# A change to a kernel

A Trainium2 kernel in raw Bass. Each change is traced through the code before it is run; then its result is given, and at the end why.

## The inputs

The reference program's inputs, by name, type and shape:

~~~text
L0_attn_a_hidden_states: float32 [8, 256, 256]
L0_attn_a_wq: float32 [256, 256]
L0_attn_a_wk: float32 [256, 256]
L0_attn_a_wv: float32 [256, 256]
L0_attn_a_wo: float32 [256, 256]
L0_attn_a_bern_u: float32 [1, 16]
L0_attn_b_wq: float32 [256, 3072]
L0_attn_b_wkv_a: float32 [256, 128]
L0_attn_b_wkv_b: float32 [64, 4096]
L0_attn_b_wo: float32 [2048, 256]
L0_attn_b_kv_norm_scale: float32 [64]
L0_ffn_W_gate: float32 [16, 256]
L0_ffn_W_qkv: float32 [768, 256]
~~~

## The kernel

This version passes the check below. Parts that the changes do not touch are left out, as marked.

~~~python
import itertools
from contextlib import ExitStack
import concourse.bass as bass
from concourse import mybir
B, T, D, H = 8, 256, 256, 16
P = 128
NT = T // P
NC = D // P
HD = D // H
NOPE, ROPE, VD, LORA = 128, 64, 128, 64
QH = NOPE + ROPE
SB, RB = T // 10, T // 2
# ... lines 13 to 41 left out
W_ABS = LORA + ROPE
# ... lines 43 to 49 left out
def hybrid_layers_kernel(nc, x_in, a_wT, a_woT, a_u, f_wT, b_wqn, b_wqp, b_wkT, b_wvT, b_wo, b_wkva,
# ... lines 51 to 57 left out
    with ctx:
        def sb(name, shape, dt=f32, stack=ctx):
            return stack.enter_context(nc.sbuf_tensor(name, shape, dt))
        def sem(name):
            return ctx.enter_context(nc.semaphore(name))
# ... lines 63 to 74 left out
        xn = sb("xn", [P, NT, D])
# ... lines 76 to 87 left out
        inv_sum = sb("inv_sum", [P, 4, NT])
        weights = sb("weights", [P, 12 * 3 * P])
        oT = sb("oT", [P, 2, T])
# ... lines 91 to 97 stand in the diff
        ident = cst[:, C_ID:C_ID + P]
        probs = weights[:, 0:4 * 3 * P].rearrange("p (h k) -> p h k", h=4)
        probsT = weights[:, 4 * 3 * P:].rearrange("p (h q) -> p h q", h=8)
        ps = [ctx.enter_context(nc.psum_tensor(f"bank{i}", [P, 512], f32)) for i in range(8)]
        ps_s, ps_t, ps_o, ps_a, ps_b = ps[0:3], ps[3:5], ps[5], ps[6], ps[7]
# ... lines 103 to 105 left out
        s_const = sem("constants_loaded")
        s_x0, s_x = sem("first_x_loaded"), sem("x_loaded")
        s_wk, s_wq, s_wf, s_id = sem("a_keys_loaded"), sem("a_queries_values_loaded"), sem("f_loaded"), sem("identity_loaded")
        s_w = sem("small_weights_loaded")
        s_fill = sem("pool_fills_done")
        s_dfill = sem("dve_fills_done")
        s_arena = sem("arena_initialised")
        s_split, s_fsplit = sem("a_weights_split"), sem("f_weights_split")
# ... lines 114 to 120 stand in the diff
            per = dict(stats=4, rstd=2, xn=1, xT=1, x_hi=1, x_lo=1, x_done=1, **own)
            return dict(kind=kind, per=per, past=0, **{n: sem(f"{layer}_{n}") for n in per})
        sa = signals("attn_a", "a", **TURNED, hT=3, q_ps=1, qr_ps=1, q_rot1=1, q_rot2=1, q_f=1, k_ps=1, kr_ps=1,
                     k_rot1=1, k_rot2=1, k_f=1, k_hi=1, k_lo=1, k_put=32, k_got0=48, k_got1=48, q_last=2, tok_ps=1, e_tok=1, e_ps=1,
                     e_dve=11, e_exp=3, v_ps=1, v_big=1, v_small=1, b_ps=1, v_done=1, rep=2, s_ps=H, maxed=H,
                     clamped=2, sT_ps=H, exp=H, guard=10, yT_ps=1, yT=1, wo_ps=NT, guarded=8)
        sf = [signals("ffn", "f", **TURNED, q_ps=1, kg_ps=2, k_sel=3, k48=3, kT_ps=1, k_stack=1, v_ps=1, v_sel=2,
                      gate=11, gate_exp=1, s_ps=STEPS, maxed=STEPS, sT_ps=STEPS, exp=STEPS, causal=STEPS)]
# ... lines 129 to 135 stand in the diff
        def wait_apart(eng, signal, value):
            eng.wait_ge(signal, value)
        def wait_since(eng, s, name, b, n):
# ... lines 139 to 145 left out
        def halves(p):
            return p[:, :].rearrange("p (t d) -> p t d", t=2)
        scope_a, scope_b, scope_c = ExitStack(), ExitStack(), ExitStack()
# ... lines 149 to 156 left out
        scope_a.close()
        sb("room_of_wb_hi", [P, NC, W_COLS], f32, scope_c)
        st_wo = sb("st_wo", [P, H, D], f32, scope_c)
# ... lines 160 to 170 stand in the diff
            for shape in shapes:
                n = 1
                for k in shape:
                    n *= k
                v, names = arena[:, lo:lo + n], "abcd"[:len(shape)]
                if len(shape) > 1:
                    v = v.rearrange(f"p ({' '.join(names)}) -> p {' '.join(names)}",
                                    **{k: m for k, m in zip(names[1:], shape[1:])})
                views.append(v)
                lo += n
            assert lo <= ARENA
            return views
        (nm, nm_row, rot1, rot2, krot1, krot2, q_f, k_f, psT, v_big, v_blk, e_row, e_s, q_bd, e_tok, b_row, yT, guard_t,
         guard_z, inf_m, hT, st_f) = cut(
# ... lines 185 to 187 left out
        st_a, = cut((NC, A_COLS))
        pT = [weights[:, i * 512:(i + 1) * 512] for i in range(9)]
        def room(lo):
            _, nm, nm_row, lg, g_s, g_d, g_e, g_eq, g_hot, g_hotv, g_pick, kv_sh, pT_more = cut(
                (lo,), (2, 2 * OCT), (2, 2, P), (NT, H), (NT, 4), (NT, H), (NT, H), (NT, H), (NT, H), (NT, H), (NT, D),
                (NT, HD), (N_PT - 9, 512))
            return dict(nm=nm, nm_row=nm_row, gate_room=(lg, g_s, g_d, g_e, g_eq, g_hot, g_hotv, g_pick, kv_sh),
                        pT=pT + [pT_more[:, i, :] for i in range(N_PT - 9)])
        sa.update(nm=nm, nm_row=nm_row)
# ... lines 197 to 206 stand in the diff
        def pe_columns(w, c, x):
            return w[:, c, W_PE:W_COLS].rearrange("p (g x j f) -> p x g j f", x=2, j=4, f=ROPE // 2)[:, x]
        X, AW, FW, WB = (x_hi, x_lo), (a_hi, a_lo), (f_hi, f_lo), (wb_hi, wb_lo)
        def cols(pair, lo, n):
            return tuple((lambda c, w=w: w[:, c, lo:lo + n]) for w in pair)
        def mm3(out_ap, lhs, rhs, stop=True):
            (lh, ll), (rh, rl) = lhs, rhs
            steps = [(l, r, c) for c in range(NC) for l, r in ((lh, rh), (lh, rl), (ll, rh))]
            for i, (l, r, c) in enumerate(steps):
                last = nc.tensor.matmul(out_ap, l(c), r(c), start=i == 0, stop=stop and i == len(steps) - 1)
            return last
        def nm_bank(s, b, o):
            return (ps_o if s is sa or s is sf[0] and (b, o) == (0, 0) else ps_r)[0:2 * OCT, 0:P]
        def dve_stats(s, b):
# ... lines 221 to 223 left out
            else:
                v.wait_ge(*at({"f": sa, "b": sf[0], "g": sm}["g" if s is sf[1] else s["kind"]], "x_done", b, 1))
# ... lines 226 to 236 left out
        def dve_normalize(s, b):
            v = nc.vector
            v.wait_ge(*at(s, "rstd", b, 2))
            if s is not sa and b == 0:
                v.wait_ge(*at(sa if s is sf[0] else sf[0] if s is sm else sm, "xT", B - 1, 1))
# ... lines 242 to 246 left out
            last.then_inc(s["xn"], 1)
        def pe_transpose_x(s, b):
            nc.tensor.wait_ge(*at(s, "xn", b, 1))
# ... lines 250 to 254 left out
        def act_x_hi(s, b):
            nc.scalar.wait_ge(*at(s, "xT", b, 1))
            nc.scalar.activation(x_hi[:, :, 0:T], halves(ps_a), ACT.Copy).then_inc(s["x_hi"], 1)
        def dve_x_lo(s, b):
            nc.vector.wait_ge(*at(s, "x_hi", b, 1))
            nc.vector.tensor_tensor(x_lo[:, :, 0:T], halves(ps_a), x_hi[:, :, 0:T].bitcast(f32),
                                    ALU.subtract).then_inc(s["x_lo"], 1)
# ... lines 262 to 267 left out
        def dve_shift_lo(s, b, o):
# ... lines 269 to 271 left out
            v.tensor_tensor(nm_row[0:2 * OCT, 1, o, :].bitcast(f32r), nm_bank(s, b, o), nm_row[0:2 * OCT, 0, o, :],
                            ALU.subtract).then_inc(s["nm_lo"], 1)
# ... lines 274 to 281 left out
        def sp_put_q(s, b):
            sp = nc.sync
            for o in range(2):
                sp.wait_ge(*(at(sa, f"q_got{o}", B - 1, 48) if s is sf[0] and b == 0 else at(s, f"q_got{o}", b, 0)))
# ... lines 286 to 300 left out
        def act_out_T(s, b, o):
            act = nc.scalar
            act.wait_ge(*at(s, "o_ps", b, o + 1))
            act.wait_ge(*at(s, "r_ps", b, o))
            act.activation(oT[:, :, :].rearrange("p i q -> p (i q)"), ps_o[:, :], ACT.Copy).then_inc(s["oT"], 1)
# ... lines 306 to 309 left out
        def dve_quotients(s, b, o):
            v = nc.vector
            v.wait_ge(*at(s, "r_ps", b, o + 1))
            if o == 0:
                v.wait_ge(*at(s, "yT_ps" if s["kind"] == "a" else "x_done", b, 0))
# ... lines 315 to 317 left out
            for g in range(2):
                lo = (o * OCT + g * G) * HD
                v.tensor_tensor(y[:, :, lo:lo + G * HD].rearrange("p t (j d) -> p t j d", j=G),
                                halves(ps_r)[:, g, :].rearrange("p (t j c) -> p t j c", t=NT, j=G)[:, :, :, 0:HD],
                                recip[:, g, :, :].unsqueeze(3).to_broadcast([P, NT, G, HD]), ALU.mult).then_inc(s["y"], 1)
# ... lines 323 to 361 left out
        def _(sp):
# ... lines 363 to 371 left out
            sp.dma_start(cst16[:, D + P:D + P + 1], a_u).then_inc(s_const, 16)
            for b in range(1, B):
                sp.dma_start(x_all[:, b * NT * D:(b + 1) * NT * D].rearrange("p (t d) -> p t d", t=NT),
# ... lines 375 to 381 stand in the diff
                    sp.wait_ge(*at(sa, f"k_got{o}", b, 0))
                for part, scratch, name in ((k_hi, scr_k[0], "k_hi"), (k_lo, scr_k[1], "k_lo")):
                    sp.wait_ge(*at(sa, name, b, 1))
                    sp.dma_start(scratch.rearrange("(c p) t -> p c t", p=P),
                                 part[:, :, :].bitcast(f32)).then_inc(sa["k_put"], 16)
            def get_k(b, o):
# ... lines 388 to 390 left out
                for row, hl in enumerate((0, 1, 0)):
# ... lines 392 to 412 left out
            def ffn(s, last_layer):
                def store(b):
                    sp.wait_ge(*at(s, "x_done", b, 1))
# ... lines 416 to 445 left out
            def place_rotated(b):
                sp.wait_ge(*at(sm, "qr_out", b, 4))
                wait_since(sp, sm, "scores", b - 2, H)
                for j in range(4):
                    for x in range(2):
                        row = (1 - j % 2) * LORA + x * (ROPE // 2)
                        sp.dma_start(qT[b % 2][row:row + 32, j:H:4, :], q_rope[32 * j:32 * j + 32, :, x, :])\
                            .then_inc(sm["q_got"], 16)
            step_f, step_g, piece = ffn(sf[0], False), ffn(sf[1], True), pieces()
            for s, b, k in steps_af():
                (step_a if s is sa else step_f)(b, k)
                if s is not sa and 3 <= b < B - 1 and k % 2 == 1:
                    if (b, k) == (3, 1):
                        sp.wait_ge(*at(sa, "x_done", B - 1, 1))
                    for into, source in itertools.islice(piece, 1 + (b == 3 and k == 1)):
                        sp.dma_start(into, source).then_inc(s_stage, 16)
# ... lines 462 to 467 stand in the diff
                place_rotated(b)
            for b, k in steps_f():
                step_g(b, k)
            sp.wait_ge(s_out, 16 * B)
        @blk.gpsimd
        def _(pool):
# ... lines 474 to 476 left out
            def residual(s, b, src, ready):
                pool.wait_ge(*ready)
                g.tensor_tensor(x_batch(b), x_batch(b), src, ALU.add).then_inc(s["x_done"], 1)
# ... lines 480 to 488 left out
            def low(b, n):
# ... lines 490 to 492 left out
                g.tensor_tensor(lo[:, :, :], f, hi[:, :, :].bitcast(f32), ALU.subtract).then_inc(sa[n + "_lo"], 1)
            def x_lo_a(b):
                pool.wait_ge(*at(sa, "x_hi", b, 1))
                g.tensor_tensor(x_lo[:, :, :], hT, x_hi[:, :, :].bitcast(f32), ALU.subtract).then_inc(sa["x_lo"], 1)
# ... lines 497 to 499 left out
            def guard(b, o, j):
                pool.wait_ge(*at(sa, "exp", b, o * OCT + (2 * j + 1 if j < G else OCT)))
# ... lines 502 to 526 left out
            def ffn(s):
                def keys_of_f(b):
# ... lines 529 to 533 left out
                    g.tensor_tensor(k48[:, :, HD:2 * HD], kv_sh, k48[:, :, 0:HD].bitcast(f32),
                                    ALU.subtract).then_inc(s["k48"], 1)
                    g.tensor_copy(k48[:, :, 2 * HD:3 * HD], k48[:, :, 0:HD].bitcast(f32)).then_inc(s["k48"], 1)
                def causal(b, k):
                    n = 2 if k % 6 < 4 else 4
                    part = s["pT"][(STEPS * b + k) % N_PT].rearrange("p (h q) -> p h q", h=n)[:, :, 0:P]
                    pool.wait_ge(*at(s, "exp", b, k + 1))
# ... lines 541 to 552 left out
            def step_b(b, par, h):
                if h == 4:
                    wait_apart(pool, *at(sm, "kva", b, 3))
                    g.tensor_scalar(rms[:, :], sq_sum[:, :], 1.0 / LORA, EPS_RMS, ALU.mult, ALU.add)\
                        .then_inc(sm["rms"], 1)
                    pool.wait_ge(*at(sm, "rms", b, 1))
                    g.tensor_tensor(rms[:, :], rms[:, :], expo[:, :], ALU.pow).then_inc(sm["rms"], 1)
                if h == 6:
                    pool.wait_ge(*at(sm, "k_tok", b, 2))
                    g.tensor_copy(kv_tok[par][:, :, W_ABS:], kv_tok[par][:, :, 0:LORA]).then_inc(sm["k_odd"], 1)
                if h - 1 in ROPE_SLOTS:
# ... lines 564 to 568 left out
                    g.tensor_tensor(q_rope[:, i, 1, :], rope1[:, 1, :], rope2[:, 1, :], ALU.add).then_inc(sm["qr_out"], 1)
# ... lines 570 to 592 left out
        def _(act):
# ... lines 594 to 596 left out
            a.activation(a_hi[:, :, 2 * D:4 * D], st_a[:, :, 2 * D:4 * D], ACT.Copy).then_inc(s_split, 1)
            def exp_a(b, k):
                o, j = k // OCT, k % OCT // 2
                act.wait_ge(*at(sa, "sT_ps", b, k + 1))
                wait_since(act, sa, "o_ps", b - 1, o + 1)
                if k % 2 == 0:
                    a.activation(pT[o * G + j], p2[0][:, :], ACT.Exp, scale=-1.0).then_inc(sa["exp"], 1)
                else:
                    a.activation(psT[j * VC:(j + 1) * VC, o, :], p2[1][0:VC, :], ACT.Exp, scale=-1.0)\
                        .then_inc(sa["exp"], 1)
            def high(b, n):
# ... lines 608 to 611 left out
                a.activation(hi[:, :, :], f, ACT.Copy).then_inc(sa[n + "_hi"], 1)
            def step_a(b, k):
                if (b, k) == (-2, 14):
                    act.wait_ge(s_wq, 32)
                    for lo, hi in ((0, 2 * D), (4 * D, 5 * D)):
                        a.activation(a_hi[:, :, lo:hi], st_a[:, :, lo:hi], ACT.Copy).then_inc(s_split, 1)
                if (b, k) == (-1, 14):
                    act.wait_ge(s_wf, 16)
                    a.activation(f_hi[:, :, :], st_f, ACT.Copy).then_inc(s_fsplit, 1)
                if k == 2 and there(b - 1):
                    act_shift_hi(sa, b - 1, 1)
                if k == 2 and there(b + 1):
                    act.wait_ge(*at(sa, "v_ps", b + 1, 0))
                    a.activation(rep_hi[:, :, :].rearrange("p c (g k) -> p c g k", g=G),
                                 hT[:, :, 0:VC].unsqueeze(2).to_broadcast([P, NC, G, VC]),
                                 ACT.Copy).then_inc(sa["rep"], 1)
# ... lines 628 to 631 left out
                if k == 9 and there(b + 1):
                    act.wait_ge(*at(sa, "v_ps", b + 1, 1))
                    wait_since(act, sa, "o_ps", b - 2, 2)
                    a.activation(v_big[:, (b + 1) % 3, :, 0:HD], halves(ps_a)[:, 1, :].rearrange("p (h d) -> p h d", h=H),
                                 ACT.Copy).then_inc(sa["v_big"], 1)
# ... lines 637 to 640 left out
                if k == 10 and there(b - 2):
                    act.wait_ge(*at(sa, "yT_ps", b - 2, 1))
                    act.wait_ge(*at(sa, "wo_ps", b - 2, 0))
                    a.activation(yT, halves(ps_r), ACT.Copy).then_inc(sa["yT"], 1)
                if k == 11 and there(b + 1):
                    act.wait_ge(*at(sa, "tok_ps", b + 1, 1))
                    act.wait_ge(*at(sa, "e_dve", b + 1, 0))
                    a.activation(e_tok[0:H, :], ps_b[0:H, T:2 * T], ACT.Copy).then_inc(sa["e_tok"], 1)
                if k == 13 and there(b + 2):
# ... lines 650 to 652 left out
                    a.activation(x_hi[:, :, :], hT, ACT.Copy).then_inc(sa["x_hi"], 1)
# ... lines 654 to 662 left out
            def ffn(s):
                def exp(b, k):
                    act.wait_ge(*at(s, "sT_ps", b, k + 1))
                    if b == 0:
                        act.wait_ge(*(at(sa, "o_ps", B - 1, 1 + (k >= G)) if s is sf[0] else at(sm, "o_ps", B - 1, H // 2)))
                    wait_since(act, s, "o_ps", b - 1, k // 6 + 1)
                    a.activation(s["pT"][(STEPS * b + k) % N_PT], p2[k % 2][:, :], ACT.Exp).then_inc(s["exp"], 1)
                def step(b, k):
# ... lines 671 to 673 left out
                    if k == 3 and there(b + 1):
                        act.wait_ge(*at(s, "q_ps", b + 1, 1))
                        act.wait_ge(*at(s, "q_put", b + 1, 0))
                        a.activation(q_hi[:, :, :], halves(ps_b), ACT.Copy).then_inc(s["q_hi"], 1)
# ... lines 678 to 690 left out
                    if k == 11 and there(b + 1):
                        act.wait_ge(*at(s, "kT_ps", b + 1, 1))
                        wait_since(act, s, "sT_ps", b - 2, STEPS)
                        a.activation(kf_stack[(b + 1) % 3][0:3 * HD, :], ps_b[0:3 * HD, 0:T],
                                     ACT.Copy, scale=HD ** -0.5).then_inc(s["k_stack"], 1)
                    if there(b - 1):
                        exp(b - 1, k)
                return step
            def weights_b(k):
                if k in (1, 2):
                    if k == 1:
                        act.wait_ge(s_stage, 16 * N_STAGED)
                    if k == 1:
                        a.activation(wb_hi[:, :, 0:W_ABS], st_pe[:, :, 0:W_ABS], ACT.Copy).then_inc(b_hi, 1)
                    else:
# ... lines 706 to 711 stand in the diff
                    a.activation(wb_hi[:, i // 2, W_ABS + (i % 2) * 512:W_ABS + (i % 2 + 1) * 512],
# ... lines 713 to 720 stand in the diff
                if h in ABS_SLOTS:
                    i = ABS_SLOTS[h]
                    act.wait_ge(*at(sm, "qa_ps", b, i + 1))
                    wait_since(act, sm, "scores", b - 2, H)
                    for j, rows in enumerate((slice(0, LORA), slice(LORA, P))):
                        last = a.activation(qT[par][rows, 4 * i + j:4 * i + 4:2, :],
                                            halves((ps_b, ps_a)[i % 2])[rows, :, :], ACT.Copy)
                    last.then_inc(sm["qa_out"], 1)
                if h == 8:
                    act.wait_ge(*at(sm, "kT_ps", b, 1))
                    a.activation(kbT[par][:, :, :], halves(ps_a), ACT.Copy, scale=-SCALE_B).then_inc(sm["kT"], 1)
            def exps_b(b, h):
# ... lines 733 to 737 left out
                last.then_inc(sm["exp"], 1)
            def copy_probs(b, h):
                act.wait_ge(*at(sm, "pT_ps", b, h + 1))
                act.wait_ge(*at(sm, "o_ps", b, h // 2 - 3))
                a.activation(probsT[:, h % 8, :], ps_t[h % 2][:, 0:3 * P], ACT.Copy).then_inc(sm["copied"], 1)
# ... lines 743 to 771 left out
        def _(dve):
# ... lines 773 to 807 left out
            def split_a(lo, hi, n):
                dve.wait_ge(s_split, n)
                v.tensor_tensor(a_lo[:, :, lo:hi], st_a[:, :, lo:hi], a_hi[:, :, lo:hi].bitcast(f32),
                                ALU.subtract).then_inc(s_low, 1)
# ... lines 812 to 817 left out
            def guard_nan(b, t):
                half = halves(ps_r)[:, t, :]
                dve.wait_ge(*at(sa, "wo_ps", b, NT))
                dve.wait_ge(*at(sa, "x_done", b, 0))
# ... lines 822 to 842 left out
            def rotate(b, n, second):
# ... lines 844 to 848 left out
                v.tensor_tensor(r, halves(bank)[:, :, 0:n_t],
                                cst[:, table:table + n_t].unsqueeze(1).to_broadcast([P, NC, n_t]),
                                ALU.mult).then_inc(sa[n + ("_rot1", "_rot2")[second]], 1)
# ... lines 852 to 866 left out
            def last_query(b):
                dve.wait_ge(*at(sa, "q_f", b, 1))
                dve.wait_ge(*at(sa, "e_ps", b, 0))
                for c in range(NC):
                    v.tensor_scalar(q_bd[:, c, :], cst[:, C_HM + c * H:C_HM + (c + 1) * H],
                                    q_f[:, c, T - 1:T], None, ALU.mult).then_inc(sa["q_last"], 1)
            def small_values(b):
                dve.wait_ge(*at(sa, "v_big", b, 1))
                wait_since(dve, sa, "o_ps", b - 3, 2)
# ... lines 876 to 898 left out
            def last_row_gate(b, e, step_n):
# ... lines 900 to 904 left out
                v.scalar_tensor_tensor(b_row[0:H, :], e_tok[0:H, :], e[14], cst16[:, 0:D],
                                       op0=ALU.mult, op1=ALU.mult).then_inc(sa["e_dve"], 1)
# ... lines 907 to 912 left out
            def step_a(b, k):
# ... lines 914 to 923 left out
                if (b, k) == (-1, 15):
                    dve.wait_ge(s_fsplit, 1)
                    v.tensor_tensor(f_lo[:, :, :], st_f, f_hi[:, :, :].bitcast(f32), ALU.subtract).then_inc(s_fsplit, 1)
# ... lines 927 to 976 left out
            def ffn(s):
# ... lines 978 to 993 left out
                def prepare_f(b, k):
# ... lines 995 to 997 left out
                    elif k == 4:
                        dve.wait_ge(*at(s, "q_hi", b, 1))
                        dve.wait_ge(*at(s, "q_put", b, 0))
                        v.tensor_tensor(q_lo[:, :, :], halves(ps_b), q_hi[:, :, :].bitcast(f32),
                                        ALU.subtract).then_inc(s["q_lo"], 1)
                    elif k == 6:
# ... lines 1004 to 1009 left out
                        v.tensor_tensor(g_d, lg, top, ALU.subtract).then_inc(s["gate"], 1)
# ... lines 1011 to 1015 left out
                        pick(0, ps_a[:, 0:D], g_hot).then_inc(s["k_sel"], 1)
                    elif k == 7:
                        pick(1, ps_b[:, 0:D], g_hot).then_inc(s["k_sel"], 1)
                    elif k == 8:
# ... lines 1020 to 1026 left out
                        v.tensor_tensor(g_hotv, g_hot, g_s[:, :, 3:4].to_broadcast([P, NT, H]),
                                        ALU.mult).then_inc(s["gate"], 1)
# ... lines 1029 to 1036 left out
                    elif k == 10:
                        dve.wait_ge(*at(s, "v_sel", b, 1))
                        wait_since(dve, s, "o_ps", b - 3, 2)
# ... lines 1040 to 1057 left out
            def low_b(n, to, source, hi):
                dve.wait_ge(b_hi, hi)
                v.tensor_tensor(wb_lo[:, to[0], to[1]], source, wb_hi[:, to[0], to[1]].bitcast(f32),
                                ALU.subtract).then_inc(b_lo, 1)
# ... lines 1062 to 1069 stand in the diff
                          (ps_a, ps_b)[i % 2][:, :], 3 + i)
                if k == 9:
                    low_b(4, (slice(0, NC), slice(0, W_ABS)), st_pe[:, :, 0:W_ABS], 2)
                    for c, x in itertools.product(range(NC), range(2)):
                        last = v.tensor_tensor(pe_columns(wb_lo, c, x), pe_staged(c, x),
                                               pe_columns(wb_hi, c, x).bitcast(f32), ALU.subtract)
                    last.then_inc(b_lo, 1)
                    dve_stats(sm, 0)
                if k == 10:
                    dve.wait_ge(b_lo, 6)
                    v.memset(mask_b[:, 0:P], 0.0).then_inc(b_mask, 1)
                    v.tensor_scalar(mask_b[:, P:2 * P], cst[:, C_MASK:C_MASK + P], -1.0, None, ALU.mult)\
                        .then_inc(b_mask, 1)
                    dve.wait_ge(b_mask, 2)
# ... lines 1084 to 1094 left out
            cosb = cst[:, C_COSB:C_COSB + NT * ROPE].rearrange("p (t d) -> p t d", t=NT)
            sinb = cst[:, C_SINB:C_SINB + NT * ROPE].rearrange("p (t d) -> p t d", t=NT)
            def step_b(b, par, h):
                if h == 2:
                    dve_x_lo(sm, b)
                elif h == 3:
                    dve.wait_ge(*at(sm, "kva_ps", b, 1))
                    link(sm, "kva", b, 1, v.tensor_copy(kva_tok[:, :, :], halves(ps_b)[:, :, 0:W_ABS]))
                    for t in range(NT):
                        lat = kva_tok[:, t, 0:LORA]
                        v.tensor_tensor_reduce(out=k_rot[:, 0, t, :], in0=lat, in1=lat, scale=1.0, scalar=0.0,
                                               op0=ALU.mult, op1=ALU.add,
                                               accum_out=sq_sum[:, t:t + 1]).then_inc(sm["kva"], 1)
                elif h == 5:
                    dve.wait_ge(*at(sm, "kva", b, 3))
                    wait_since(dve, sm, "o_ps", b - 2, H // 2)
                    link(sm, "k_tok", b, 1, rotary((k_rot[:, 0], k_rot[:, 1]), kva_tok[:, :, LORA:W_ABS],
                                                   cosb, sinb, NT))
                    v.tensor_tensor(kv_tok[par][:, :, LORA:W_ABS], k_rot[:, 0], k_rot[:, 1], ALU.add)
# ... lines 1114 to 1120 stand in the diff
                    bank = halves((ps_a, ps_b)[i % 2])
# ... lines 1122 to 1128 stand in the diff
                    last.then_inc(sm["qr_dve"], 1)
            def maxima_b(b, h):
                dve.wait_ge(*at(sm, "scores", b, h + 1))
                dve.wait_ge(*at(sm, "pT_ps", b, h - 3))
                for t in range(NT):
                    part = slice(t * P, t * P + (t + 1) * P)
                    last = v.tensor_tensor_reduce(out=probs[:, h % 4, part], in0=ps_s[h % 2][:, part],
                                                  in1=mask_b[:, (1 - t) * P:2 * P], scale=1.0, scalar=FLT_MAX,
                                                  op0=ALU.add, op1=ALU.min, accum_out=neg_max[:, h % 4, t:t + 1])
                last.then_inc(sm["maxed"], 1)
            def normalize_probs(b, h):
                dve.wait_ge(*at(sm, "exp", b, h + 1))
                link(sm, "normed", b, 2 * h + 1, v.reciprocal(inv_sum[:, h % 4, :], sums[:, h % 4, :]))
                for t, (lo, n) in enumerate(((0, P), (P, 2 * P))):
# ... lines 1143 to 1148 stand in the diff
            step_f, step_g = ffn(sf[0]), ffn(sf[1])
            for s, b, k in steps_af():
                (step_a if s is sa else step_f)(b, k)
# ... lines 1152 to 1157 left out
            dve.wait_ge(*at(sf[0], "o_ps", B - 1, 2))
            maxima_b(0, 0)
            for b in range(B):
                for h in range(H):
                    if h + 1 < H:
# ... lines 1163 to 1168 stand in the diff
                    if h == 2 and b > 0:
                        residual_b(b - 1)
                    if h == 12 and b + 2 < B:
                        dve_stats(sm, b + 2)
                    if h == 14 and b + 2 < B:
                        dve_normalize(sm, b + 2)
# ... lines 1175 to 1180 stand in the diff
                    step_g(b, k)
        @blk.tensor
        def _(pe):
            mm, transpose = nc.tensor.matmul, nc.tensor.transpose
            begin(pe, sa)
            pe.wait_ge(s_id, 16)
            def scores_a(b, k):
# ... lines 1188 to 1191 left out
                for t in range(NT):
                    last = mm(p1[k % 2][:, t * KA_PAD:t * KA_PAD + KA_EVEN], q_stack[b % 2][0:STK, k, t * P:(t + 1) * P],
                              ka_stack[b % 2][0:STK, k, 0:KA_EVEN], start=True, stop=True)
                last.then_inc(sa["s_ps"], 1)
            def scores_aT(b, k):
# ... lines 1197 to 1199 left out
                pe.wait_ge(*at(sa, "exp", b, k - 1))
# ... lines 1201 to 1206 left out
            def turn_maxima_a(b, o):
                pe.wait_ge(*at(sa, "clamped", b, o + 1))
                wait_since(pe, sa, "oT", b - 1, o)
# ... lines 1210 to 1212 left out
            def attend_a(b, o):
                if b + 1 < B:
                    pe.wait_ge(*at(sa, "nm_lo", b + 1, o + 1))
                elif o == 0:
                    pe.wait_ge(*at(sf[0], "nm_lo", 0, 1))
# ... lines 1218 to 1225 left out
            def attend_small(b, o):
# ... lines 1227 to 1230 left out
                last.then_inc(sa["o_ps"], 1)
            def untranspose_a(b, o):
                pe.wait_ge(*at(sa, "oT", b, o + 1))
                if o == 0:
                    wait_since(pe, sa, "guarded", b - 1, 4)
                else:
                    pe.wait_ge(*at(sa, "y", b, 3))
                    if b == B - 1:
                        pe.wait_ge(*at(sf[0], "nm_lo", 0, 2))
                pe_turn_out(sa, b, o)
            def transpose_y(b):
                pe.wait_ge(*at(sa, "y", b, 6))
                for c in range(NC):
                    for t in range(NT):
                        last = transpose(halves(ps_r)[:, c, t * P:(t + 1) * P], y[:, t, c * P:(c + 1) * P], ident)
                last.then_inc(sa["yT_ps"], 1)
# ... lines 1247 to 1253 stand in the diff
                    last = mm(halves(ps_r)[:, t, :], yT[:, c, t * P:(t + 1) * P], wo_a[:, c, :], start=c == 0,
                              stop=c == NC - 1)
                last.then_inc(sa["wo_ps"], 1)
            def project_a(b, n, turned, c):
                if c == 0 and n == "k":
                    pe.wait_ge(*(at(sa, "e_dve", b - 1, 1) if turned else at(sa, "x_lo", b, 1)))
                elif c == 0:
# ... lines 1261 to 1263 left out
                bank, w = (ps_a, ps_b)[turned], 2 * (n == "k") + turned
                lo, n_t = (T - RB, KA_PAD) if n == "k" else (0, T)
                last = mm3(halves(bank)[:, c, 0:n_t], cols(AW, w * D + c * P, P), cols(X, lo, n_t))
                if c == NC - 1:
                    last.then_inc(sa[n + ("r_ps" if turned else "_ps")], 1)
            def values_a(b):
# ... lines 1270 to 1272 left out
                mm3(ps_a[:, D:2 * D], cols(X, P, P), cols(AW, 4 * D, D)).then_inc(sa["v_ps"], 1)
            def last_token(b):
                pe.wait_ge(*at(sa, "q_rot2", b, 1))
                tok = tuple((lambda c, w=w: w[:, c, E_TOK:E_TOK + 1].to_broadcast([P, P])) for w in X)
                mm3(ps_b[:, T:2 * T], tok, cols(AW, 4 * D, D)).then_inc(sa["tok_ps"], 1)
# ... lines 1278 to 1284 left out
            def spread_row(b):
# ... lines 1286 to 1288 left out
                else:
                    pe.wait_ge(*at(sa, "oT", b - 2, 2))
                mm(spread_bank(b), cst16[:, D:D + P], b_row[0:H, :], start=True, stop=True).then_inc(sa["b_ps"], 1)
# ... lines 1292 to 1341 left out
            def ffn(s):
                def scores_f(b, k):
# ... lines 1344 to 1352 left out
                    for i in range(n):
                        last = mm(o[:, i, :], q_stack[b % 2][0:STK, h + i, t * P:(t + 1) * P],
                                  kf_stack[b % 3][0:STK, 0:(t + 1) * P], start=False, stop=i == n - 1,
                                  skip_group_check=True)
                    last.then_inc(s["s_ps"], 1)
                def scores_T(b, k):
                    if k % 6 == 0:
                        pe.wait_ge(*at(s, f"shift{k // 6}", b, 32))
                    pe.wait_ge(*at(s, "exp", b, k - 1))
# ... lines 1362 to 1364 left out
                def turn_maxima(b, o):
                    pe.wait_ge(*at(s, "maxed", b, 6 * o + 6))
                    if s is sf[0] and b == 0:
                        pe.wait_ge(*(at(sa, "y", B - 1, 3) if o else at(sa, "oT", B - 2, 2)))
# ... lines 1369 to 1373 left out
                def attend_f(b, o, part):
                    items = [s["pT"][(STEPS * b + 6 * o + i) % N_PT] for i in range(6)]
                    if part == 0:
                        pe.wait_ge(*(at(sa, "oT", B - 1, 2) if s is sf[0] and (b, o) == (0, 0) else at(s, "oT", b, o)))
# ... lines 1378 to 1390 left out
                    if part == 2:
                        last.then_inc(s["o_ps"], 1)
                def untranspose_f(b, o):
                    pe.wait_ge(*at(s, "oT", b, o + 1))
                    pe.wait_ge(*(at(sa, "guarded", B - 1, 4) if s is sf[0] and (b, o) == (0, 0) else at(s, "y", b, 3 * o)))
# ... lines 1396 to 1400 left out
                def project_q(b, c):
                    if c == 0:
                        pe.wait_ge(*at(s, "x_lo", b, 1))
                        pe.wait_ge(*(at(sa, "e_dve", B - 1, 1) if s is sf[0] and b == 0 else at(s, "k_stack", b, 0)))
# ... lines 1405 to 1407 left out
                def project_kg(b, t):
                    if t == 1:
                        pe.wait_ge(*at(s, "q_lo", b, 1))
                    mm3((ps_a, ps_b)[t][:, 0:D + H], cols(X, t * P, P), cols(FW, F_K, D + H)).then_inc(s["kg_ps"], 1)
                def prepare_f(b, k):
# ... lines 1413 to 1421 left out
                    elif k == 10:
                        pe.wait_ge(*at(s, "k48", b, 3))
                        for t in range(NT):
                            last = transpose(ps_b[0:3 * HD, t * P:(t + 1) * P], k48[:, t, :].bitcast(f32), ident)
                        last.then_inc(s["kT_ps"], 1)
                def step(b, k):
                    if s is sf[0] and (b, k) == (-1, 0):
                        pe.wait_ge(s_fsplit, 2)
                        pe.wait_ge(s_dfill, N_DVE_FILLS)
                    if s is sf[0] and (b, k) == (0, 0):
                        pe.wait_ge(*at(sa, "maxed", B - 1, H))
                    if s is sf[0] and (b, k) == (1, 0):
                        pe.wait_ge(*at(sa, "exp", B - 1, H))
                    if s is sf[1] and (b, k) == (0, 0):
# ... lines 1436 to 1442 stand in the diff
                        scores_T(b - 1, k)
                    if k in (0, 6) and there(b - 2):
                        untranspose_f(b - 2, k // 6)
# ... lines 1446 to 1453 left out
                    if k == 10 and there(b + 2):
                        if s is sf[0] and b == -2:
# ... lines 1456 to 1465 left out
            def weights_b(k):
                if k > 7:
                    return
                if k == 0:
                    pe.wait_ge(s_stage, 16 * N_STAGED)
                    pe.wait_ge(*at(sf[0], "k_stack", B - 1, 1))
                    pe.wait_ge(*at(sf[0], "v_sel", B - 1, 1))
                elif k > 1:
                    pe.wait_ge(*((b_mvo, k - 1) if k < 6 else (b_lo, k - 5)))
                bank, i = (ps_a, ps_b)[k % 2], k % 4
                if k < 4:
                    for r in range(2):
                        for j in range(2):
                            h = (2 * i + r) * 2 + j
                            last = mm(bank[j * LORA:(j + 1) * LORA, r * D:(r + 1) * D], st_wv[:, h, :], st_wo[:, h, :],
                                      start=True, stop=True)
                else:
                    for e in range(8):
                        h = (i % 2) * 8 + e
                        last = mm(bank[:, e * LORA:(e + 1) * LORA], st_wqn[:, h, (i // 2) * P:(i // 2 + 1) * P],
                                  st_wk[:, h, :], start=True, stop=True)
                last.then_inc(b_prep, 1)
            def after_pair(b, p, work):
                if p >= 0:
                    work(b, p)
                elif b > 0:
# ... lines 1492 to 1498 stand in the diff
                                  probsT[:, (2 * p + j) % 8, lo:lo + n], start=k == 0, stop=k == 1,
# ... lines 1500 to 1511 stand in the diff
                    if b == 0:
                        pe.wait_ge(b_lo, 6)
                        pe.wait_ge(b_mvo, 4)
                    pe.wait_ge(*at(sm, "qa_out", b, 0))
                    pe_transpose_x(sm, b)
                elif h == 3:
                    pe.wait_ge(*at(sm, "x_lo", b, 1))
                    for t in range(NT):
                        last = mm3(halves(ps_b)[:, t, 0:192], cols(X, t * P, P), cols(WB, 0, 192))
# ... lines 1521 to 1555 left out
            def turn_probs(b, h):
                pe.wait_ge(*at(sm, "normed", b, 2 * h + 2))
                pe.wait_ge(*at(sm, "copied", b, h - 1))
                for i in range(3):
                    last = transpose(ps_t[h % 2][:, i * P:(i + 1) * P], probs[:, h % 4, i * P:(i + 1) * P], ident)
                last.then_inc(sm["pT_ps"], 1)
# ... lines 1562 to 1566 left out
            pe.wait_ge(*at(sf[0], "y", B - 1, 6))
            pe.wait_ge(*at(sf[0], "oT", B - 1, 2))
# ... lines 1569 to 1659 left out
~~~

## The check

Each version is built for the chip and then run in the instruction-level simulator with its race detector on. The run must end, and the outputs must be finite and agree with the reference within bounds. A version can fail by a data race, a semaphore race, a deadlock, NaN or inf, wrong values, a read of memory that it has not written, or a refusal by the build. The simulator fills memory that was never written with NaN and refuses most reads of bytes that still belong to an earlier tile.

## Change 1, to the kernel above

~~~diff
--- before.py
+++ after.py
@@ -91,7 +91,6 @@
         recip = sb("recip", [P, 2, NT, G])
         y = sb("y", [P, NT, D])
         k48 = sb("k48", [P, NT, 3 * HD], f32r)
-        norm_bc = sb("norm_bc", [P, LORA])
         sq_sum = sb("sq_sum", [P, NT])
         rms = sb("rms", [P, NT])
         arena = sb("arena", [P, ARENA])
@@ -114,7 +113,7 @@
         s_low, s_expo = sem("a_weights_low"), sem("exponent_filled")
         s_stage = sem("attn_b_weights_staged")
         s_out = sem("out_stored")
-        b_rope, b_prep, b_hi, b_lo, b_mvo, b_mask = sem("b_rope"), sem("b_prep"), sem("b_hi"), sem("b_lo"), sem("b_mvo"), sem("b_mask")
+        b_mhi, b_rope, b_prep, b_hi, b_lo, b_mvo, b_mask = sem("b_mhi"), sem("b_rope"), sem("b_prep"), sem("b_hi"), sem("b_lo"), sem("b_mvo"), sem("b_mask")
         TURNED = dict(q_hi=1, q_lo=1, q_put=32, q_got0=48, q_got1=48, nm_ps=2, nm_hi=2, nm_lo=2, shift0=32, shift1=32,
                       o_ps=2, oT=2, r_ps=2, y=6)
         def signals(layer, kind, **own):
@@ -129,7 +128,7 @@
         sf.append({**sf[0], "past": B})
         sm = signals("attn_b", "b", kva_ps=1, kva=3, rms=2, k_tok=2, k_odd=1, kT_ps=1, kT=1, qa_ps=4, qa_out=4, qr_ps=4,
                      qr_dve=4, qr_out=4, q_got=128, normed=2 * H, wo_ps=H // 2, scores=H, maxed=H,
-                     exp=H, pT_ps=H, copied=H, oT=H // 2, o_ps=H // 2)
+                     exp=H, pT_ps=H, copied=H, oT=H // 2, o_lo=H // 2, o_ps=H // 2)
         def at(s, name, b, n):
             per = s["per"][name]
             return s[name], b * per + ((s["past"] + 1) * per + n)
@@ -160,11 +159,10 @@
         scope_c.close()
         wb_hi = sb("wb_hi", [P, NC, W_COLS], f32r, scope_b)
         wb_lo = sb("wb_lo", [P, NC, W_COLS], f32r, scope_b)
-        m_vo = sb("m_vo", [P, H // 2, D], f32, scope_b)
-        kva_tok = sb("kva_tok", [P, NT, W_ABS], f32, scope_b)
-        kv_tok = [sb(f"kv_tok{i}", [P, NT, W_ABS + LORA], f32, scope_b) for i in range(2)]
-        kbT = [sb(f"kbT{i}", [P, 2, T], f32, scope_b) for i in range(2)]
-        k_rot = sb("k_rot", [P, 2, NT, ROPE], f32, scope_b)
+        m_hi = sb("m_hi", [P, H // 2, D], f32r, scope_b)
+        m_lo = sb("m_lo", [P, H // 2, D], f32r, scope_b)
+        o_hi = sb("o_hi", [P, T], f32r, scope_b)
+        o_lo = sb("o_lo", [P, T], f32r, scope_b)
         scope_b.close()
         def cut(*shapes):
             lo, views = 0, []
@@ -197,10 +195,15 @@
         sf[0].update(room(0))
         sf[1].update(room(2 * H * T))
         _, st_wqn, st_wk, st_wv, st_pe = cut((H * T,), (H, D), (H, LORA), (H, LORA), (NC, W_ABS + H * ROPE))
-        qT1, qT0, q_rope, rope_b, _, mask_b = cut((H, T), (H, T), (4, 2, T), (2, T), (1536,), (2 * P,))
+        qT1, qT0, q_rope, rope_b, kbT, kv_tok1, norm_bc, _, mask_b = cut((H, T), (H, T), (4, 2, T), (2, T), (2, 2, T),
+                                                                       (NT, W_ABS + LORA), (LORA,), (LORA,), (2 * P,))
+        kbT = [kbT[:, 0], kbT[:, 1]]
+        kv_tok = [y[:, :, 0:W_ABS + LORA], kv_tok1]
+        kva_tok = oT[:, 1, :].rearrange("p (t d) -> p t d", t=NT)
         qT = [qT0, qT1]
         rope2 = q_lo[:, :, :].bitcast(f32)
         h_pos = rope1
+        k_rot = oT[:, 0, :].rearrange("p (n t d) -> p n t d", n=2, t=NT)
         def pe_staged(c, x):
             return st_pe[:, c, W_ABS:].rearrange("p (h x f) -> p h x f", x=2, f=ROPE // 2)[:, :, x, :]\
                 .rearrange("p (g j) f -> p g j f", j=4)
@@ -375,7 +378,6 @@
                              x_in[b].rearrange("(t p) d -> p t d", p=P)).then_inc(s_x, 16)
             sp.dma_start(wo_a[:, :, :], a_woT.rearrange("(c p) n -> p c n", p=P)).then_inc(s_w, 16)
             sp.dma_start(st_f, f_cols).then_inc(s_wf, 16)
-            sp.dma_start(norm_bc[:, :], b_norm.partition_broadcast(P)).then_inc(s_w, 16)
             begin(sp, sm)
             def put_k(b):
                 for o in range(2):
@@ -462,6 +464,7 @@
                 if s is not sa and (b, k) == (B - 1, 11):
                     sp.wait_ge(b_lo, 6)
                     sp.dma_start(rope_b, consts[:, C_END:C_ALL].rearrange("p (n t) -> p n t", n=2)).then_inc(b_rope, 16)
+                    sp.dma_start(norm_bc, b_norm.partition_broadcast(P)).then_inc(b_rope, 16)
                 if s is not sa and (b, k) == (B, 10):
                     place_rotated(0)
             for b in range(1, B):
@@ -706,6 +709,10 @@
                         for c, x in itertools.product(range(NC), range(2)):
                             last = a.activation(pe_columns(wb_hi, c, x), pe_staged(c, x), ACT.Copy)
                         last.then_inc(b_hi, 1)
+                if k in range(1, 5):
+                    i = k - 1
+                    act.wait_ge(b_prep, k)
+                    a.activation(m_hi[:, 2 * i:2 * i + 2, :], halves((ps_a, ps_b)[i % 2]), ACT.Copy).then_inc(b_mhi, 1)
                 if k in range(5, 9):
                     i = k - 5
                     act.wait_ge(b_prep, k)
@@ -713,8 +720,8 @@
                                  (ps_a, ps_b)[i % 2][:, :], ACT.Copy).then_inc(b_hi, 1)
             def act_ctx(b, p):
                 act.wait_ge(*at(sm, "o_ps", b, p + 1))
-                act.wait_ge(*at(sm, "wo_ps", b, p - 1))
-                a.activation(oT[:, p % 2, :], halves(ps_o)[:, p % 2, :], ACT.Copy).then_inc(sm["oT"], 1)
+                act.wait_ge(*at(sm, "wo_ps", b, p))
+                a.activation(o_hi[:, :], halves(ps_o)[:, p % 2, :], ACT.Copy).then_inc(sm["oT"], 1)
             def step_b(b, par, h):
                 if h == 2:
                     act_x_hi(sm, b)
@@ -1062,8 +1069,9 @@
             def weights_b(k):
                 if k in range(1, 5):
                     i = k - 1
-                    dve.wait_ge(b_prep, k)
-                    v.tensor_copy(m_vo[:, 2 * i:2 * i + 2, :], halves((ps_a, ps_b)[i % 2])).then_inc(b_mvo, 1)
+                    dve.wait_ge(b_mhi, k)
+                    v.tensor_tensor(m_lo[:, 2 * i:2 * i + 2, :], halves((ps_a, ps_b)[i % 2]),
+                                    m_hi[:, 2 * i:2 * i + 2, :].bitcast(f32), ALU.subtract).then_inc(b_mvo, 1)
                 if k in range(5, 9):
                     i = k - 5
                     low_b(i, (i // 2, slice(W_ABS + (i % 2) * 512, W_ABS + (i % 2 + 1) * 512)),
@@ -1114,7 +1122,7 @@
                     dve.wait_ge(*at(sm, "rms", b, 2))
                     for t in range(NT):
                         last = v.scalar_tensor_tensor(kv_tok[par][:, t, 0:LORA], kva_tok[:, t, 0:LORA],
-                                                      rms[:, t:t + 1], norm_bc[:, :], op0=ALU.mult, op1=ALU.mult)
+                                                      rms[:, t:t + 1], norm_bc, op0=ALU.mult, op1=ALU.mult)
                     last.then_inc(sm["k_tok"], 1)
                 if h in ROPE_SLOTS:
                     i = ROPE_SLOTS[h]
@@ -1122,7 +1130,7 @@
                     dve.wait_ge(*at(sm, "qr_ps", b, i + 1))
                     dve.wait_ge(*at(sm, "qr_out", b, i))
                     if (b, i) == (0, 0):
-                        dve.wait_ge(b_rope, 16)
+                        dve.wait_ge(b_rope, 32)
                     v.tensor_tensor(rope1[:, :, :], bank, rope_b[:, 0:1, :].to_broadcast([P, 2, T]), ALU.mult)
                     for x in range(2):
                         last = v.tensor_tensor(rope2[:, x, :], bank[:, 1 - x, :], rope_b[:, 1, :], ALU.mult)
@@ -1143,6 +1151,10 @@
                     p = probs[:, h % 4, lo:lo + n]
                     last = v.tensor_scalar(p, p, inv_sum[:, h % 4, t:t + 1], None, ALU.mult)
                 last.then_inc(sm["normed"], 1)
+            def sums_lo(b, p):
+                dve.wait_ge(*at(sm, "oT", b, p + 1))
+                v.tensor_tensor(o_lo[:, :], halves(ps_o)[:, p % 2, :], o_hi[:, :].bitcast(f32),
+                                ALU.subtract).then_inc(sm["o_lo"], 1)
             def residual_b(b):
                 dve.wait_ge(*at(sm, "wo_ps", b, H // 2))
                 v.tensor_tensor(x_batch(b), ps_s[2][:, :], x_batch(b), ALU.add).then_inc(sm["x_done"], 1)
@@ -1163,6 +1175,10 @@
                         maxima_b(b, h + 1)
                     elif b + 1 < B:
                         maxima_b(b + 1, 0)
+                    if h % 2 == 1 and h > 1:
+                        sums_lo(b, (h - 3) // 2)
+                    elif h == 1 and b > 0:
+                        sums_lo(b - 1, H // 2 - 1)
                     normalize_probs(b, h)
                     if b + 1 < B:
                         step_b(b + 1, 1 - b % 2, h)
@@ -1175,6 +1191,7 @@
                     if b == B - 1:
                         for n in steps_beside_b(h):
                             step_g(*n)
+            sums_lo(B - 1, H // 2 - 1)
             residual_b(B - 1)
             for b in range(B + 2):
                 for k in range(STEPS):
@@ -1247,7 +1264,7 @@
             def project_y(b, t):
                 pe.wait_ge(*at(sa, "yT", b, 1))
                 if b == 0:
-                    pe.wait_ge(s_w, 32)
+                    pe.wait_ge(s_w, 16)
                 if b == B - 1:
                     pe.wait_ge(*at(sf[0], "nm_lo", 1, 1))
                 for c in range(NC):
@@ -1436,7 +1453,7 @@
                         pe.wait_ge(*at(sm, "copied", B - 1, H))
                     if s is sf[1] and (b, k) == (1, 0):
                         pe.wait_ge(*at(sm, "x_done", B - 1, 1))
-                        pe.wait_ge(*at(sm, "oT", B - 1, H // 2))
+                        pe.wait_ge(*at(sm, "o_lo", B - 1, H // 2))
                     if there(b):
                         scores_f(b, k)
                     if there(b - 1):
@@ -1492,7 +1509,7 @@
                     work(b - 1, p + H // 2)
             def attend_b(b, p):
                 pe.wait_ge(*at(sm, "copied", b, 2 * p + 2))
-                pe.wait_ge(*at(sm, "oT", b, p))
+                pe.wait_ge(*at(sm, "o_lo", b, p))
                 for k, (lo, n) in enumerate(((0, T), (T, P))):
                     for j in range(2):
                         last = mm(halves(ps_o)[j * LORA:(j + 1) * LORA, p % 2, T - n:T], kv_tok[b % 2][:, k, 0:LORA],
@@ -1500,12 +1517,14 @@
                                   skip_group_check=True)
                 last.then_inc(sm["o_ps"], 1)
             def project_b(b, p):
-                pe.wait_ge(*at(sm, "oT", b, p + 1))
+                pe.wait_ge(*at(sm, "o_lo", b, p + 1))
                 if p == 0:
                     pe.wait_ge(*at(sm, "x_done", b, 0))
                 for t in range(NT):
-                    last = mm(halves(ps_s[2])[:, t, :], oT[:, p % 2, t * P:(t + 1) * P], m_vo[:, p, :],
-                              start=p == 0 and t == 0, stop=p == H // 2 - 1, skip_group_check=True)
+                    for i, (o, m) in enumerate(((o_hi, m_hi), (o_hi, m_lo), (o_lo, m_hi))):
+                        last = mm(halves(ps_s[2])[:, t, :], o[:, t * P:(t + 1) * P], m[:, p, :],
+                                  start=p == 0 and t == 0 and i == 0, stop=p == H // 2 - 1 and i == 2,
+                                  skip_group_check=True)
                 last.then_inc(sm["wo_ps"], 1)
             def step_b(b, par, h):
                 if h == 1:
~~~

### Trace

1. Hunks in order.
- `norm_bc` leaves its own SBUF tensor; semaphore `b_mhi` and signal `o_lo=H // 2` appear.
- Scope_b drops `m_vo`, `kva_tok`, `kv_tok`, `kbT`, `k_rot` and gains `m_hi`, `m_lo`, `o_hi`, `o_lo` in f32r.
- The arena cut gains `kbT`, `kv_tok1`, `norm_bc`. `kv_tok[0]` becomes a view of `y`; `kva_tok` and `k_rot` become the halves of `oT`.
- SP: the norm load moves behind `b_lo` 6 and onto `b_rope`.
- ACT: `m_hi` copies; `act_ctx` writes `o_hi` and waits `wo_ps` p.
- DVE: `m_lo` by subtraction, `norm_bc` view, `b_rope` 32, `sums_lo` at odd h and once after the loop.
- PE: `s_w` 16, waits on `o_lo`, three products in `project_b`.

2. Shapes. The second cut is 4096+4096+2048+512 = 10752, then `kbT` 1024, `kv_tok1` 2*192 = 384, `norm_bc` 64, gap 64, which ends at 12288. The old gap was 1536, so `mask_b` keeps 12288..12544. There are nine names for nine shapes. `kva_tok` is 256 = 2*128 and `k_rot` is 256 = 2*2*64. Both fit their `oT` half.

3. Space. Old scope_b extras were 2048+256+768+1024+256 = 4352 words. The new ones are 2048+2048+256+256 = 4608. That is 1 KiB more per partition, less 256 bytes of `norm_bc`. The total cannot be formed because the earlier scopes are left out.

4. Does the new arena content hit staged weights? `st_wqn` starts at 4096 and `st_pe` spans 10240..12544. Its last reader is the `low_b(4, ...)` group, which leads to `b_lo` 6. SP waits for that before the norm DMA. Later `sf[1]` has its gate room from 8192: 32+512+200+512+32 = 1288, ending at 9480, below `kbT`. Its `pT_more` is written by `exp(0, ...)`, which waits `at(sm, "o_ps", B - 1, H // 2)`, so `kbT` and `kv_tok1` are finished by then.

5. Weight preparation. PE fills ps_a at k=0 and raises `b_prep` to 1. ACT k=1 waits 1, copies to `m_hi`, `b_mhi` 1. DVE waits 1 and subtracts from the same bank, `b_mvo` 1. PE k=2 reuses ps_a after `b_mvo` 1. The last is k=4: `b_mvo` 4, then PE k=5 waits 4. ACT and DVE never read the bank together. ACT k=1 does its `wb_hi` copy first on `s_stage`, which PE has also passed, so no cycle forms. DVE reads at most one PSUM operand.

6. Context split. `act_ctx(b,p)` waits `o_ps` p+1 and `wo_ps` p, so the single `o_hi` is free of project p-1, which itself waited `o_lo` p. `sums_lo` waits `oT` p+1, so `o_lo` is free as well. `attend_b(b,p)` waits `o_lo` p, so both readers of bank ps_o are done. At p=0 the count is the whole previous batch; at p=7 the residual waits `wo_ps` 8. In `project_b` only `p == 0 and t == 0 and i == 0` has start. The Trainium skill's PSUM page says the first write clears the whole bank's bits and later first writes overwrite, so t=1 is sound.

7. Can `sums_lo` deadlock? DVE at h=3 waits for `oT` 1 before `normalize_probs(b,3)`. That needs `attend_b(b,0)`, which needs `copied` 2, normed at h=1. At h=1 with b>0 it is `sums_lo(b-1,7)`, needing heads 14 and 15, both already normed. Data alone closes no cycle. Where PE issues `attend_b` against `turn_probs(b,3)` is left out, so this stays open.

8. Who orders the first read of `norm_bc`? Formerly it came at the start on `s_w`. Now its only waiter is `dve.wait_ge(b_rope, 32)` inside `if h in ROPE_SLOTS` for (0,0). The read is the `scalar_tensor_tensor` that completes `k_tok`, and Pool consumes `k_tok` 2 at h=6. So the read lies at h of 5 or so, and the printed order puts the rope block after it. The values of `ROPE_SLOTS` are left out. Only a first slot at h of 4 or less would cover the read; with a later one, the DMA write and the DVE read are unordered.

9. Are `y` and `oT` free when batch 0 of layer b is prepared? `dve_stats(sm, 0)` runs at `weights_b` k=9, beside f's step b=B-1. SP calls `place_rotated(0)` at f step (B, 10), which needs `qr_out` 4 of batch 0. So `step_b(0, 0, h)` appears to run beside f's steps of b=B. The exact calls are left out.

10. What does f do at b=B? `if k in (0, 6) and there(b - 2): untranspose_f(b - 2, k // 6)` turns out batch B-2; batch B-1 follows at b=B+1, k=0 and 6. Each has `act_out_T`, which writes all of `oT[:, :, :]`, and `dve_quotients`, which writes `y`. Its waits include `o_ps`, `r_ps` for ACT and `r_ps`, `x_done` for DVE.

11. Follow `kva_tok`. DVE writes `oT[:, 1, :]` at h=3 after `kva_ps` 1 and reads it at h=5. ACT writes `oT` for (B-2, 1) and then (B-1, 0), waiting only for `o_ps` and `r_ps` of f. Neither wait says that DVE has read `kva_tok` or `k_rot`. These readers formerly had their own bytes, and the diff adds no wait to `act_out_T` or at h=3.

12. Follow `kv_tok[0]`. DVE writes `y[:, :, 0:192]` at h=5 and Pool writes columns 128..191 at h=6. Pool's residual for f reads `y` of B-2, and the h=5 block visibly waits only `kva`, sm's `o_ps` and `rms`, not f's `x_done`. Then `dve_quotients(sf[0], B-1, o)` writes y's columns again before `attend_b(0, ...)` reads the keys. On that order the values would be lost too.

13. Could the end waits save it? PE's `at(sf[0], "y", B - 1, 6)` stands after f's steps and guards PE's later work, not the early writes of `step_b(0)`.

14. Weighing. The split arithmetic, the single `o_hi` and the arena cut hold. The weak places are the views of `y` and `oT`, live while f's last batches still use those buffers, and the late `norm_bc` load. Both would show in the race detector before values are compared. A deadlock through `sums_lo` ranks below. The left-out calls of `step_b(0)` keep some doubt. The forecast is a data race on `oT` or `y` around the change from f to b.

Verdict before the run: it fails with a data race (chance of passing: 36 in 100).

### Result

The version failed with a data race.

~~~text
RaceCondition: Single-core race (core 0)
WRITE(oT) without proper synchronization with prior op READ(oT) which is DVE instruction #927, but this WRITE is only synchronized with DVE instructions through #925.
Prior Instruction I-6800 : DVE TENSOR_TENSOR_REDUCE wait:S[attn_b_kva]>=4 out=[dt.float32@oT_set:[[512, 128], [1, 64]], dt.float32@sq_sum_set:[[2, 128], [1, 1]]] in=[dt.float32@oT_set+256:[[512, 128], [1, 64]], dt.float32@oT_set+256:[[512, 128], [1, 64]], 0, 1] isa_opcode=174 verify=True op_name=TENSOR_TENSOR_REDUCE rd1_en=True subdim=0 shape=CustomDveShape.TTSS imm2=0.0 row=1 perf_max=0 stateful=False 
Current Instruction I-3282 : ACT Activation wait:S[ffn_r_ps]>=15 out=[dt.float32@oT_set:[[512, 128], [1, 512]]] in=[dt.float32@bank5_set:[[512, 128], [1, 512]], 0, 1, 0] func=ActivationFunctionType.Copy  update:S[ffn_oT]++1
~~~

## Trying a fix

Step 11 found it: `attn_b_kva` >= 4 marks batch 0's squaring, the prior read of `oT_set+256` (`kva_tok`), DVE #927; `ffn_r_ps` >= 15 marks f's `act_out_T(B - 2, 1)`, ordered only through #925. Step 12's `y` view needs the same cure, step 8's `norm_bc` a wait.

~~~diff
--- before.py
+++ after.py
@@ -196,8 +196,8 @@
         sf[1].update(room(2 * H * T))
         _, st_wqn, st_wk, st_wv, st_pe = cut((H * T,), (H, D), (H, LORA), (H, LORA), (NC, W_ABS + H * ROPE))
-        qT1, qT0, q_rope, rope_b, kbT, kv_tok1, norm_bc, _, mask_b = cut((H, T), (H, T), (4, 2, T), (2, T), (2, 2, T),
+        qT1, qT0, q_rope, rope_b, kbT, kv_tok0, norm_bc, _, mask_b = cut((H, T), (H, T), (4, 2, T), (2, T), (2, 2, T),
                                                                        (NT, W_ABS + LORA), (LORA,), (LORA,), (2 * P,))
         kbT = [kbT[:, 0], kbT[:, 1]]
-        kv_tok = [y[:, :, 0:W_ABS + LORA], kv_tok1]
+        kv_tok = [kv_tok0, y[:, :, 0:W_ABS + LORA]]
         kva_tok = oT[:, 1, :].rearrange("p (t d) -> p t d", t=NT)
         qT = [qT0, qT1]
@@ -205,4 +205,6 @@
         h_pos = rope1
         k_rot = oT[:, 0, :].rearrange("p (n t d) -> p n t d", n=2, t=NT)
+        key_rooms = [(kbT[1][:, 1, :].rearrange("p (t d) -> p t d", t=NT),
+                      kbT[1][:, 0, :].rearrange("p (n t d) -> p n t d", n=2, t=NT)), (kva_tok, k_rot)]
         def pe_staged(c, x):
             return st_pe[:, c, W_ABS:].rearrange("p (h x f) -> p h x f", x=2, f=ROPE // 2)[:, :, x, :]\
@@ -1104,4 +1106,5 @@
             sinb = cst[:, C_SINB:C_SINB + NT * ROPE].rearrange("p (t d) -> p t d", t=NT)
             def step_b(b, par, h):
+                kva_tok, k_rot = key_rooms[b > 0]
                 if h == 2:
                     dve_x_lo(sm, b)
@@ -1117,8 +1120,12 @@
                     dve.wait_ge(*at(sm, "kva", b, 3))
                     wait_since(dve, sm, "o_ps", b - 2, H // 2)
+                    if b == 1:
+                        dve.wait_ge(*at(sf[0], "x_done", B - 1, 1))
                     link(sm, "k_tok", b, 1, rotary((k_rot[:, 0], k_rot[:, 1]), kva_tok[:, :, LORA:W_ABS],
                                                    cosb, sinb, NT))
                     v.tensor_tensor(kv_tok[par][:, :, LORA:W_ABS], k_rot[:, 0], k_rot[:, 1], ALU.add)
                     dve.wait_ge(*at(sm, "rms", b, 2))
+                    if b == 0:
+                        dve.wait_ge(b_rope, 32)
                     for t in range(NT):
                         last = v.scalar_tensor_tensor(kv_tok[par][:, t, 0:LORA], kva_tok[:, t, 0:LORA],
~~~

Batch 0 now prepares its keys in `kbT[1]`, idle until batch 1, and keeps them in the arena; `kva_ps` implies `b_lo` 6, so the staged weights there are dead. Batch 1 takes `oT` and `y` likely after f's last quotients, with `x_done` covering Pool's read. No space is added. Risks are a left-out order that makes a new wait block, and `sums_lo` against PE's unseen order, a deadlock the race could hide. Passing is likelier than not. Chance of passing: 70 in 100.

The patched version passed the check.

The pass confirms the cure: batch 0's latents leave `oT`, so f's late copy meets none of their readers. That `kv_tok[0]` had to leave `y`, and the waits on `x_done` and `b_rope` 32, were not tested alone and rest on left-out lines. "`norm_bc` a wait" says too much: step 8 left that open, as `ROPE_SLOTS` is hidden. Batch 0 gives up the `oT` views. The patched version was not run on a chip.

## Why change 1 failed

The deciding rule is that two engines touching the same bytes need an order between them when at least one of them writes. The Trainium skill's architecture page says engines run in parallel and calls unsynchronised access to the same memory a real hazard. Before the change, `kva_tok` and `k_rot` had tensors of their own in scope_b, so nothing clashed. On a chip, ACT could overwrite latents that the DVE still needs (not run).

The trace in hindsight. The forecast of a data race was right, and step 11 decided it. It named only the read at h=5, while the read in the message is the squaring at h=3. Step 9 placed `step_b(0, 0, h)` beside f's steps of b=B and admitted that the calls are left out; step 10 placed f's turn-out of batch B-2 at the same steps.

Step 14 goes too far with "Both would show in the race detector", since it counts the late `norm_bc` load among the weak places. Step 8 had left that load open, and no message names it. The patched version adds a wait in front of the read, so its pass cannot tell whether one was missing.

The pass settles step 7's deadlock doubt for the checker, since `sums_lo` stays where it was. Step 12's second fault, `y` under batch 0, is likely, but no message names it. Step 12 is also wrong that the DVE writes `y[:, :, 0:192]`: its writes cover columns 0..127, and Pool writes 128..191.

To carry over. When private scratch becomes a view of a buffer that other code still uses, list that code's writes and reads of the buffer. Each old use, a write with its reads, must be ordered wholly before the new use or wholly after it. Either order is enough, and it may come through waits on other engines or from program order on one engine where that order is kept.
